# A change to a kernel

A Trainium2 kernel in Tile for eight cores. Each change is traced through the code before it is run; then its result is given, and at the end why.

## The inputs

From the reference program:

~~~python
kernel_name = 'mk_sandwich_d1_jaxref_r8_cbb9bd'
_drawn_inputs = setup_float32
def setup_float32(seed: int=0):
    np.random.seed(seed)
    _w = jnp.asarray
    def _L0_attn_setup():
        import jax, jax.numpy as jnp
        import numpy as np
        B, S, E, H = (2, 256, 512, 32)
        D = E // H
        ROPE_BASE = 10000.0
        MASK_VAL = -66504.0
        def _rope(x, cos, sin):
            x1, x2 = jnp.split(x, 2, axis=-1)
            return jnp.concatenate([x1 * cos - x2 * sin, x2 * cos + x1 * sin], axis=-1)
        key = jax.random.key(0)
        k1, k2, k3, k4, k5 = jax.random.split(key, 5)
        return {'hidden_states': jax.random.normal(k1, (B, S, E), dtype=jnp.float32), 'qkv_w': jax.random.normal(k2, (E, 3 * E), dtype=jnp.float32) * 0.02, 'qkv_b': jax.random.normal(k3, (3 * E,), dtype=jnp.float32) * 0.02, 'out_w': jax.random.normal(k4, (E, E), dtype=jnp.float32) * 0.02, 'out_b': jax.random.normal(k5, (E,), dtype=jnp.float32) * 0.02}
    _L0_attn_in = _L0_attn_setup()
    def _L0_ffn_setup():
        import jax, jax.numpy as jnp
        import numpy as np
        H = 512
        I = 256
        E = 16
        TOPK = 4
        SI = 256
        key = jax.random.key(0)
        ks = jax.random.split(key, 9)
        s = 0.02
        return {'hidden_states': jax.random.normal(ks[0], (2, 256, H), dtype=jnp.float32), 'gate_w': jax.random.normal(ks[1], (E, H), dtype=jnp.float32) * s, 'bias': jnp.zeros((E,), dtype=jnp.float32), 'Wg': jax.random.normal(ks[2], (E, I, H), dtype=jnp.float32) * s, 'Wu': jax.random.normal(ks[3], (E, I, H), dtype=jnp.float32) * s, 'Wd': jax.random.normal(ks[4], (E, H, I), dtype=jnp.float32) * s, 'Sg': jax.random.normal(ks[5], (SI, H), dtype=jnp.float32) * s, 'Su': jax.random.normal(ks[6], (SI, H), dtype=jnp.float32) * s, 'Sd': jax.random.normal(ks[7], (H, SI), dtype=jnp.float32) * s}
    _L0_ffn_in = _L0_ffn_setup()
    _d = {'L0_attn_hidden_states': _L0_attn_in['hidden_states'], 'L0_attn_qkv_w': _L0_attn_in['qkv_w'], 'L0_attn_qkv_b': _L0_attn_in['qkv_b'], 'L0_attn_out_w': _L0_attn_in['out_w'], 'L0_attn_out_b': _L0_attn_in['out_b'], 'L0_ffn_gate_w': _L0_ffn_in['gate_w'], 'L0_ffn_bias': _L0_ffn_in['bias'], 'L0_ffn_Wg': _L0_ffn_in['Wg'], 'L0_ffn_Wu': _L0_ffn_in['Wu'], 'L0_ffn_Wd': _L0_ffn_in['Wd'], 'L0_ffn_Sg': _L0_ffn_in['Sg'], 'L0_ffn_Su': _L0_ffn_in['Su'], 'L0_ffn_Sd': _L0_ffn_in['Sd']}
    _x0 = _d['L0_attn_hidden_states']
    _d['L0_attn_hidden_states'] = jax.random.normal(jax.random.fold_in(jax.random.key(0), 1), (2, 512, 512), dtype=_x0.dtype)
    del _x0
    return _d
def setup_float32(seed=0):
    import zlib
    import numpy as np
    out = dict(_drawn_inputs(seed))
    spreads = {'L0_ffn_bias': (0.0, 0.1)}
    factors = {}
    for name, (base, spread) in spreads.items():
        noise = np.random.default_rng([zlib.crc32(name.encode()), seed]).standard_normal(out[name].shape)
        drawn = base * np.exp(spread * noise) if base else spread * noise
        out[name] = jnp.asarray(drawn.astype(out[name].dtype))
    for name, factor in factors.items():
        out[name] = (out[name] * factor).astype(out[name].dtype)
    return out
def setup_inputs():
    return {k: jnp.asarray(v).astype(jnp.bfloat16) for k, v in setup_float32(0).items()}
~~~

## The kernel

This version passes the check below. Parts that the changes do not touch are left out, as marked.

~~~python
import numpy as np
import ml_dtypes
from concourse import mybir
import concourse.bass as bass
AF = mybir.ActivationFunctionType
ALU = mybir.AluOpType
AX = mybir.AxisListType
ET = mybir.EngineType
BF = mybir.dt.bfloat16
F32 = mybir.dt.float32
ALL = ("core_a", "core_b", "hbm")
GROUPS = [list(range(8))]
def input_shard_spec():
    return {
        "L0_ffn_Wg": (ALL, None, None),
        "L0_ffn_Wu": (ALL, None, None),
        "L0_ffn_Wd": (ALL, None, None),
        "L0_ffn_Sg": (ALL, None),
        "L0_ffn_Su": (ALL, None),
        "L0_ffn_Sd": (ALL, None),
    }
def _consts():
# ... lines 23 to 46 left out
class Plan:
    LAT = 0.2
    def __init__(self):
        self.steps, self.tags, self.rank, self.filler = [], {}, 1.0, None
    def buf(self, tag, cap=1):
        return {"tag": tag, "cap": cap, "left": 0, "free": 0.0, "taken": False}
    def add(self, eng, dur, fn=None, deps=(), uses=(), alt=None):
        st = {"eng": eng, "dur": dur, "ways": [(eng, dur, fn)] + ([alt] if alt else []), "deps": [d for d in deps if d],
              "uses": list(uses), "end": None, "rank": self.rank, "n": len(self.steps)}
        for u in st["uses"]:
            u["left"] += 1
        self.steps.append(st)
        return st
# ... lines 60 to 74 left out
    def run(self, t0, **over):
# ... lines 76 to 81 left out
        for st in reversed(self.steps):
            prio[st["n"]] = st["dur"] + max([prio[q["n"]] + self.LAT for q in succ.get(st["n"], [])], default=0.0)
        free = {e: t0 for e in ("PE", "ACT", "DVE", "POOL", "DMA", "LD", "SP")}
        free.update(over)
        todo = list(self.steps)
        while todo:
            best, by = None, {}
            for st in todo:
                for way in st["ways"]:
                    t = self.start(st, way[0], free)
                    if t is not None:
                        by.setdefault(way[0], []).append((t, st, way))
            assert by, [q["n"] for q in todo]
            for cand in by.values():
                m = min(c[0] for c in cand)
                c = min((c for c in cand if c[0] <= m + 0.05), key=lambda c: (-c[1]["rank"], -prio[c[1]["n"]], c[1]["n"]))
# ... lines 98 to 111 left out
            if fn:
                fn()
        return max(st["end"] for st in self.steps if st["eng"] != "DMA"), free["DMA"]
def kernel(tc, ins, outs):
    nc = tc.nc
    V, A, P, T = nc.vector, nc.scalar, nc.gpsimd, nc.tensor
# ... lines 118 to 131 left out
    with tc.sbuf_pool(name="w", bufs=1) as wp, tc.sbuf_pool(name="k", bufs=1) as kp, \
# ... lines 133 to 135 left out
        def filler(gap):
            if idle:
                for _ in range(min(12, int(gap / 0.27 + 0.3))):
                    T.matmul(idle["p"], lhsT=still[:, 0:128], rhs=still[:, 0:idle["p"].shape[-1]], start=idle["own"], stop=idle["own"])
        def bigt():
            return big.tile([128, 2, 512], F32, name="bigt")
        def smt(shape=(128, 512), dt=F32, tag=None):
            if tag is None:
                tag = "att%d" % (turns[0] % 2)
                turns[0] += 1
            t = sm.tile([128, 512], F32, name="ps_" + tag, tag=tag, bufs=1)
            v = t[:] if dt == F32 else t[:].bitcast(dt)
            v = v[0:shape[0], 0:int(np.prod(shape[1:]))]
            names = "abc"[:len(shape) - 1]
            if len(names) > 1:
                v = v.rearrange("p (%s) -> p %s" % (" ".join(names), " ".join(names)), **dict(zip(names[1:], shape[2:])))
            return v
        cb = wp.tile([128, 645], BF, name="cb")
        tabp = wp.tile([24, 1152], BF, name="tabp")
        xx = wp.tile([128, 8, 512], BF, name="xx")
        xb, xn = xx[:, 0:4, :], xx[:, 4:8, :]
        wq = wp.tile([128, 4, 3, 128], BF, name="wq")
        bq = wp.tile([1, 3, 128], BF, name="bq")
        wgu = wp.tile([128, 2, 2, 2, 512], BF, name="wgu")
        wgn, wun = wgu[:, 0], wgu[:, 1]
        wdn = wp.tile([128, 2, 4, 256], BF, name="wdn")
        wo = wp.tile([128, 4, 512], BF, name="wo")
        gw = wp.tile([16, 512], BF, name="gw")
        gb = wp.tile([64, 16], BF, name="gb")
        ssn = wp.tile([64, 512], BF, name="ssn")
        sdn = wp.tile([64, 256], BF, name="sdn")
# ... lines 167 to 182 left out
        nc.sync.dma_start(out=sdn[:], in_=Sd[:, :])
        nc.sync.dma_start(out=wo[:], in_=Wo.rearrange("(k p) n -> p k n", p=128))
        nc.sync.dma_start(out=gw[:], in_=gate_w[:, :])
        nc.sync.dma_start(out=gb[:], in_=gbias[:].partition_broadcast(64))
        ident = cb[:, 0:128]
        spread = (cb[:, 128:256], cb[:, 384:512])
        turn = (cb[:, 256:384], cb[:, 512:640])
        ind = cb[:, 640:644]
        tab = wp.tile([128, 2, 512], F32, name="tab")
        neg = wp.tile([128, 1], F32, name="neg")
        ones = wp.tile([1, 128], BF, name="ones")
        row0 = wp.tile([128, 64], BF, name="row0")
        mh = wp.tile([128, 1], F32, name="mh")
        still = wp.tile([128, 512], BF, name="still")
        xnT = wp.tile([128, 4, 512], BF, name="xnT")
        bc = wp.tile([128, 2], F32, name="bc")
        bvb = wp.tile([128, 128], F32, name="bvb")
        qS = [wp.tile([128, 2, 256], BF, name=f"qS{h}") for h in range(2)]
        kF = [wp.tile([128, 2, 256], BF, name=f"kF{h}") for h in range(2)]
        vE = [wp.tile([128, 2, 8, 17], BF, name=f"vE{h}") for h in range(2)]
        ab = wp.tile([128, 2, 2, 2], F32, name="ab")
        abm = wp.tile([128, 2, 2], F32, name="abm")
        gwT = wp.tile([128, 4, 16], BF, name="gwT")
        ms = wp.tile([128, 384], BF, name="ms")
        NU = 5
        units = [(e, nm, ib) for e in range(2) for nm in "gud" for ib in range(2)]
        every = [wp.tile([128, 8, 512], BF, name="all%d%s%d" % u) for u in units]
        alls = wp.tile([128, 8, 384], BF, name="alls")
        fin = wp.tile([128, 8, 512], BF, name="fin")
        crs = [wp.tile([128, 8, 32], BF, name=f"cr{h}") for h in range(2)]
        cT = [wp.tile([128, 8, 32], BF, name=f"cT{h}") for h in range(2)]
        WA = {u: t_ for u, t_ in zip(units, every)}
        mine = {}
        for n, (e, nm, ib) in enumerate(units):
            if e == 0:
                m = xb[:, ib, :] if nm == "d" else wp.tile([128, 512], BF, name=f"m{nm}{ib}")[:]
# ... lines 219 to 226 left out
        def gather_unit(n):
            dst, src = (alls, ms[:]) if n == 12 else (every[n], mine[n])
            inc = main.remote_dma_broadcast_einops(dst[:], src, remote_sem=main.sems[n], local_sem=main.sems[17],
                                                   repeat="R p c -> S p R c")
            main.wait_inc(main.sems[n], inc, acquire=[dst[:]])
        def send(hf):
            inc = main.remote_dma_broadcast_einops(crs[hf][:], cT[hf][:], remote_sem=main.sems[13 + hf], rearrange="R p S c -> S p R c")
            main.wait_inc(main.sems[13 + hf], inc, acquire=[crs[hf][:]])
        def all_left():
            main.wait_inc(main.sems[17], 13 * nc.gpsimd.remote_dma_broadcast_local_sem_inc,
                          acquire_for_writing=[mine[n] for n in range(12)] + [ms[:]], block_collective=True)
        def blocks_of(hf, ti):
            if ti == 0:
                return [(0, 0, 256), (1, 256, 256)]
            return [(2 * hf, 0, 256 * hf), (2 * hf + 1, 256, 256 * hf + 128)]
        def score_tile(hf, pr, ti):
            hb, r0 = pr // 2, 64 * (pr % 2)
            ps = bigt()
            for j, c, q0 in blocks_of(hf, ti):
                for u in range(2):
                    r = r0 + 32 * u
                    q_ = q0 - 256 * hf
                    T.matmul(ps[:, u, c:c + 256 - q_], lhsT=kF[j // 2][r:r + 32, hb, 128 * (j % 2):128 * (j % 2) + 128],
                             rhs=qS[hf][r:r + 32, hb, q_:256], start=True, stop=True)
            return ps
        def exp_tile(hf, ps, ti, pts, name=None):
            blocks = blocks_of(hf, ti)
            w = blocks[-1][1] + 256 * hf + 256 - blocks[-1][2]
            pt = dp.tile([128, 2, 512], BF, name=name or ("ptd" if ti else "pto"))
            A.activation(out=pt[:, :, 0:w], in_=ps[:, :, 0:w], func=AF.Exp)
            for j, c, q0 in blocks:
                pts[j] = (pt, c, q0)
        def mask_tile(hf, pts):
            dg = pts[2 * hf][0][:].rearrange("p u (a c) -> p u a c", c=256)[:, :, :, 0:128]
            P.affine_select(out=dg, in_=dg, pattern=[[0, 2], [0, 2], [1, 128]], compare_op=ALU.is_ge, fill=0.0, base=0,
                            channel_multiplier=-1)
        def weigh(hf, pr, pts, tag=None):
            pv = smt((128, 2, 2, 17), tag=tag)
            for u in range(2):
                for i in range(2):
                    nj = 2 * hf + i + 1
                    for j in range(nj):
                        pt, c, q0 = pts[j]
                        c += 256 * hf + 128 * i - q0
                        T.matmul(pv[:, i, u, :], lhsT=pt[:, u, c:c + 128], rhs=vE[j // 2][:, j % 2, 2 * pr + u, :],
                                 start=(j == 0), stop=(j == nj - 1))
            return pv
        def normalize(hf, pr, pv, cx):
            rc = dp.tile([128, 2, 2], F32, name="rc")
            V.reciprocal(out=rc[:], in_=pv[:, :, :, 16])
            V.tensor_tensor(out=cx[:, :, 2 * pr:2 * pr + 2, :], in0=pv[:, :, :, 0:16],
                            in1=rc[:].unsqueeze(3).to_broadcast([128, 2, 2, 16]), op=ALU.mult)
        def context(hf):
            return dp.tile([128, 2, 8, 16], BF, name=f"cx{hf}", bufs=1)
        def turn_context(cx):
            cps = smt((128, 2, 128), BF, tag="att0")
            for i in range(2):
                T.transpose(cps[:, i, :], cx[:, i, :, :].rearrange("p h c -> p (h c)"), ident)
            return cps
        def copy_context(hf, cps):
            V.tensor_copy(out=cT[hf][:], in_=cps[:].rearrange("p i (s c) -> p (i s) c", c=32))
        def attention_again():
            mx = wp.tile([128, 4, 256], BF, name="mx", tag="wq")
            V.memset(mx[:], 0.0)
            mask = wp.tile([128, 128], BF, name="mask", tag="still2")
# ... lines 292 to 294 left out
            for i in range(4):
                n = 128 * (i + 1)
                for pr in range(4):
# ... lines 298 to 304 left out
                    for u in range(2):
                        T.matmul(ps[:, u, 128 * i:n], lhsT=ident, rhs=mask[:], start=False, stop=True)
                    c0 = 64 * pr + 16
                    V.tensor_reduce(out=mx[:, i, c0:c0 + 33:32], in_=ps[:, :, 0:n], axis=AX.X, op=ALU.max)
            pm = bigt()
            for hb in range(2):
# ... lines 311 to 313 left out
            for h in range(2):
                V.tensor_tensor(out=qS[h][:], in0=pm[:, :, 256 * h:256 * h + 256], in1=qS[h][:], op=ALU.add)
            cx = context(0)
            for pr in range(4):
# ... lines 318 to 322 left out
        def unit(S, B, n, tag, done, loaded=True):
# ... lines 324 to 330 left out
            def turn_it():
                h["p"] = smt((128, 4, 128), BF, tag=tag)
                for k in range(4):
                    T.transpose(h["p"][:, k, :], srcs[k], ident)
# ... lines 335 to 341 left out
            dst = mine[n].rearrange("p (k c) -> p k c", c=128)
            return S("ACT", 0.5, lambda: A.copy(out=dst, in_=h["p"][:]), [st] + after, [b_],
                     alt=("DVE", 0.35, lambda: V.tensor_copy(out=dst, in_=h["p"][:])))
        oki = wp.tile([1, 1], mybir.dt.int32, name="oki")
        with tc.manual_schedule(engines={ET.PE, ET.Activation, ET.DVE, ET.Pool}):
            pl = Plan()
            pl.filler = filler
            S, B = pl.add, pl.buf
            def evac(dst, src, dep, b_, act, dve):
                return S("ACT", act, lambda: A.copy(out=dst, in_=src()), [dep], [b_],
                         alt=("DVE", dve, lambda: V.tensor_copy(out=dst, in_=src())))
            pl.rank = 6
            ld = {}
            prev = None
            for nm, d in (("cb", 2.4), ("x0", 0.8), ("x1", 0.47), ("x2", 0.47), ("x3", 0.47), ("bq", 0.3), ("wk", 0.73), ("wq", 0.73),
                          ("wv", 0.73), ("g0", 0.8), ("u0", 0.8), ("d0", 0.8), ("g1", 0.8), ("u1", 0.8), ("d1", 0.8), ("s", 0.3),
                          ("wo", 1.6), ("gw", 0.1)):
                prev = ld[nm] = S("LD", d, None, [prev])
            def consts():
                V.memset(ones[:], 1.0)
                V.memset(mh[:], -0.5)
                V.memset(still[:], 0.0)
            c0 = S("DVE", 0.5, consts)
            h0 = {}
            def warm_up():
                h0["w"] = smt(tag="tok")
                for _ in range(8):
                    T.matmul(h0["w"][:], lhsT=still[:, 0:128], rhs=still[:], start=True, stop=True)
            def warm_more():
                for _ in range(5):
                    T.matmul(h0["w"][:], lhsT=still[:, 0:128], rhs=still[:], start=True, stop=True)
            b_w = B("tok")
            wu = S("PE", 2.9, warm_up, [c0], [b_w])
            def consts2():
                for h in range(2):
                    V.memset(vE[h][:], 1.0)
                V.memset(row0[:], 0.0)
                V.memset(row0[0:1, :], 1.0)
            pl.rank = 5
            c2 = S("DVE", 0.8, consts2, [c0])
            ng = S("DVE", 0.1, lambda: V.tensor_copy(out=neg[:], in_=cb[:, 644:645]), [ld["cb"]])
            bt_ = B("big", 2)
            def tabs():
                h0["t"] = bigt()
                for c in range(2):
                    T.matmul(h0["t"][:, c, :], lhsT=tabp[:, 1024:1152], rhs=tabp[:, 512 * c:512 * c + 512], start=True, stop=True)
            tb0 = S("PE", 0.9, tabs, [ld["cb"], wu], [bt_])
            S("PE", 1.5, warm_more, [tb0], [b_w])
            tbc = [S("ACT", 0.65, lambda h=h: A.copy(out=tab[:, :, 256 * h:256 * h + 256], in_=h0["t"][:, :, 256 * h:256 * h + 256]),
                     [tb0], [bt_]) for h in range(2)]
            pl.rank = 6
            xT, flips = [], []
            for q in range(4):
                pl.rank = (6, 5.8)[q // 2]
                st, mv = kp.tile([128, 6], F32, name=f"l{q}_st"), kp.tile([128, 2], F32, name=f"l{q}_mv")
                rs, ve = kp.tile([128, 1], F32, name=f"l{q}_rs"), kp.tile([128, 1], F32, name=f"l{q}_ve")
                s1 = S("DVE", 0.6, lambda q=q, st=st: V.bn_stats(out=st[:], in_=xb[:, q, :]), [ld[f"x{q}"]])
                s2 = S("DVE", 0.07, lambda st=st, mv=mv: V.bn_aggr(out=mv[:], in_=st[:]), [s1])
                s3 = S("DVE", 0.07, lambda mv=mv, ve=ve: V.tensor_scalar(out=ve[:], in0=mv[:, 1:2], scalar1=1e-5, scalar2=None,
                                                                         op0=ALU.add), [s2])
                s4 = S("POOL", 0.51, lambda rs=rs, ve=ve: P.tensor_tensor(out=rs[:], in0=ve[:], in1=mh[:], op=ALU.pow), [s3, c0])
                s5 = S("DVE", 0.33, lambda q=q, mv=mv, rs=rs: V.tensor_scalar(
                    out=xn[:, q, :], in0=xb[:, q, :], scalar1=mv[:, 0:1], scalar2=rs[:, 0:1], op0=ALU.subtract, op1=ALU.mult), [s4])
                h, tag = {}, ("att0", "att1")[q % 2]
                b_ = B(tag)
                def flip(q=q, h=h, tag=tag):
                    h["p"] = smt((128, 4, 128), BF, tag=tag)
                    for e in range(4):
                        T.transpose(h["p"][:, e, :], xn[:, q, 128 * e:128 * e + 128], ident)
                s6 = S("PE", 0.3, flip, [s5, ld["cb"]], [b_])
                flips.append(s6)
                xT.append(evac(xnT[:, :, 128 * q:128 * q + 128], lambda h=h: h["p"][:], s6, b_, 0.5, 0.35))
            pl.rank = 6
            b_ = B("tok")
            def bias():
                h0["b"] = smt((128, 130), tag="tok")
                for s in range(2):
                    T.matmul(h0["b"][:, s:s + 1], lhsT=bq[:, s, :], rhs=ones[:, 0:1], start=True, stop=True)
                T.matmul(h0["b"][:, 2:130], lhsT=ones[:], rhs=bq[:, 2, :], start=True, stop=True)
            def bias_out():
                V.tensor_copy(out=bc[:], in_=h0["b"][:, 0:2])
                V.tensor_copy(out=bvb[:], in_=h0["b"][:, 2:130])
            bi = S("PE", 0.2, bias, [ld["bq"], c0], [b_])
            bo_ = S("DVE", 0.27, bias_out, [bi], [b_])
            rows = {}
            kdone, vs = [], []
            pcs_ = {(s, h): kp.tile([128, 2, 256], BF, name=f"pc{s}{h}") for s in range(2) for h in range(2)}
            for hf in range(2):
                pl.rank = (6, 5.8)[hf]
                for s in (1, 0):
                    b_, hpr = (B("f"), {}) if s else (B("big", 2), {})
                    def proj(i, s=s, hpr=hpr, hf=hf):
                        if i == 0:
                            hpr["p"] = smt((128, 256), tag="f") if s else bigt()[:, 0, 0:256]
                        q = 2 * hf + i
                        for k in range(4):
                            T.matmul(hpr["p"][:, 128 * i:128 * i + 128], lhsT=wq[:, k, s, :], rhs=xnT[:, k, 128 * q:128 * q + 128],
                                     start=(k == 0), stop=(k == 3))
# ... lines 440 to 443 left out
                    def rot(c, s=s, pc=pc, hpr=hpr, hf=hf):
                        V.scalar_tensor_tensor(out=pc[:, c, :], in0=hpr["p"], scalar=bc[:, s:s + 1], in1=tab[:, c, 256 * hf:256 * hf + 256],
                                               op0=ALU.add, op1=ALU.mult)
                    pcs = [S("DVE", 0.4, lambda c=c, f=rot: f(c), [st, bo_, tbc[hf]], [b_]) for c in range(2)]
                    tag = ("f", "tok")[s] if hf else "big"
                    b2, h2 = B(tag, 1 if hf else 2), {}
                    def rope(c, h2=h2, pc=pc, tag=tag):
                        if c == 0:
                            h2["p"] = (smt(tag=tag) if tag != "big" else bigt()[:, 0, :]).rearrange("p (a c) -> p a c", a=2)
                        for hb in range(2):
                            T.matmul(h2["p"][:, hb, :], lhsT=(spread, turn)[c][hb], rhs=pc[:, c, :], start=(c == hb == 0),
                                     stop=(c == hb == 1))
# ... lines 456 to 459 left out
                                        alt=("DVE", 0.6, lambda h2=h2, hf=hf: V.tensor_copy(out=qS[hf][:], in_=h2["p"])))
# ... lines 461 to 465 left out
                for t in (2 * hf, 2 * hf + 1):
                    tag, h = ("att1", "att0")[t % 2], {}
                    b_ = B(tag)
                    def proj_v(t=t, h=h, tag=tag):
                        h["p"] = smt(tag=tag)
                        for k in range(4):
                            T.matmul(h["p"][:, 0:128], lhsT=xnT[:, k, 128 * t:128 * t + 128], rhs=wq[:, k, 2, :], start=(k == 0),
                                     stop=(k == 3))
                    st = S("PE", 0.28, proj_v, [xT[t], ld["wv"]], [b_])
                    vs.append(S("DVE", 0.22, lambda t=t, h=h: V.tensor_tensor(
                        out=vE[t // 2][:, t % 2, :, 0:16], in0=h["p"][:, 0:128].rearrange("p (h c) -> p h c", c=16),
                        in1=bvb[:].rearrange("p (h c) -> p h c", c=16), op=ALU.add), [st, bo_, c2], [b_]))
            pl.rank = 6
            b_ = B("f")
            def scratch():
                idle.update(p=smt(tag="f"), own=True)
# ... lines 482 to 486 left out
            for pr in range(4):
# ... lines 488 to 490 left out
                last = S("PE", 0.42, lambda h=h, pr=pr: h.update(p=score_tile(0, pr, 1)), [rows[1, 0], rows[0, 0], last], [b_])
                ex = S("ACT", 0.72, lambda h=h, pts=pts, pn=pn: exp_tile(0, h["p"], 1, pts, pn), [last], [b_, pb_])
                mk = S("POOL", 0.6, lambda pts=pts: mask_tile(0, pts), [ex], [pb_])
                tag = "att%d" % (pr % 2)
                b_ = B(tag)
# ... lines 496 to 498 left out
            tu = S("PE", 0.15, lambda: h0.update(c=turn_context(cx)), norms, [b_])
            turned = S("DVE", 0.22, lambda: copy_context(0, h0["c"]), [tu], [b_])
            pl.rank = 5.7
            abs_ = [S("DVE", 0.63, lambda s=s, h=h, t_=t_: V.tensor_reduce(out=ab[:, h, s, :], in_=t_[h][:], axis=AX.X, op=ALU.max,
                                                                          apply_absolute_value=True), [rows[s, h]])
                    for h in range(2) for s, t_ in ((1, kF), (0, qS))]
            pb = wp.tile([128, 2], BF, name="pb")
            okh = wp.tile([1, 8], F32, name="okh")
            def product():
                V.tensor_tensor(out=abm[:], in0=ab[:, 0], in1=ab[:, 1], op=ALU.max)
                V.tensor_tensor(out=pb[:], in0=abm[:, 0, :], in1=abm[:, 1, :], op=ALU.mult)
            s1 = S("DVE", 0.15, product, abs_)
            b_ = B("tok")
            def bound():
                h0["bnd"] = smt((1, 8), tag="tok")
                for hb in range(2):
                    T.matmul(h0["bnd"][:, 4 * hb:4 * hb + 4], lhsT=pb[:, hb:hb + 1], rhs=ind, start=True, stop=True)
            s2 = S("PE", 0.1, bound, [s1], [b_])
            s3 = S("DVE", 0.1, lambda: V.tensor_scalar(out=okh[:], in0=h0["bnd"][:], scalar1=60.0, scalar2=None, op0=ALU.is_le), [s2], [b_])
            s4 = S("DVE", 0.1, lambda: V.tensor_reduce(out=oki[:], in_=okh[:], axis=AX.X, op=ALU.min), [s3])
            tps, sent = [], {}
            for n in range(NU):
                pl.rank = 5 if n < 2 else 2
                w = unit(S, B, n, "tok", tps)
                if n < 2:
                    sent[n] = S("DMA", 2.9, None, [S("POOL", 0.1, lambda n=n: gather_unit(n), [w, sent.get(n - 2)]), sent.get(n - 1)])
            bo_s, xo = xn[:, 0, :], xn[0:64, 1:3, :]
            def more():
                nc.sync.dma_start(out=xn[0:1, 0, :], in_=bo.rearrange("(o c) -> o c", o=1))
                xor = x.rearrange("b (h s j) e -> b j h s e", h=2, s=8)
                for b in range(2):
                    for h in range(2):
                        nc.sync.dma_start(out=xn[32 * b:32 * b + 32, 1 + h, :], in_=xor[b, :, h, bass.ds(own, 1), :])
            st = S("POOL", 0.5, lambda: P.memset(bo_s, 0.0), [flips[0]])
            S("SP", 0.1, more, [st] + flips[1:3])
            t_end, d_end = pl.run(8.8, DMA=21.3, ACT=11.0)
            turned_at = turned["end"]
        ok = nc.values_load(oki[:, 0:1], engines=(ET.PE, ET.Activation, ET.DVE, ET.Pool), min_val=0, max_val=1)
        with tc.If(ok == 0):
            attention_again()
        with tc.manual_schedule(engines={ET.PE, ET.Activation, ET.DVE, ET.Pool}):
            pl = Plan()
            pl.filler = filler
            S, B = pl.add, pl.buf
            onesc = kp.tile([128, 64], BF, name="onesc")
            nsgw = kp.tile([64, 16], F32, name="nsgw")
            gbh = kp.tile([64, 16], F32, name="gbh")
            m4 = [kp.tile([64, 8], F32, name=f"m4_{h}") for h in range(2)]
            def gate_consts():
                V.memset(onesc[:], 1.0)
                V.memset(tiny[:], 0.0)
                V.tensor_scalar(out=gbh[:], in0=gb[:], scalar1=0.5, scalar2=None, op0=ALU.add)
                for h in range(2):
                    V.memset(m4[h][:, 4:8], -3e38)
            def gate_sum():
                ps = hold["gs"] = smt((64, 16), tag="tok")
                for k in range(4):
                    T.matmul(ps[:], lhsT=onesc[:], rhs=gwT[:, k, :], start=(k == 0), stop=(k == 3))
            hold = {}
            gs0 = S("DVE", 0.3, gate_consts)
            def evac(dst, src, dep, b_, act, dve):
                return S("ACT", act, lambda: A.copy(out=dst, in_=src()), [dep], [b_],
                         alt=("DVE", dve, lambda: V.tensor_copy(out=dst, in_=src())))
            pl.rank = 6.5
            b_ = B("tok")
            def gate_t():
                hold["g"] = smt((128, 4, 16), BF, tag="tok")
                for k in range(4):
                    T.transpose(hold["g"][:, k, :], gw[:, 128 * k:128 * k + 128], ident[0:16, 0:16])
            st = S("PE", 0.2, gate_t, [], [b_])
            gcp = S("DVE", 0.1, lambda: V.tensor_scalar(out=gwT[:], in0=hold["g"][:], scalar1=0.5, scalar2=None, op0=ALU.mult), [st], [b_])
            b_ = B("tok")
            gsm = S("PE", 0.1, gate_sum, [gs0, gcp], uses=[b_])
            gsum = S("DVE", 0.1, lambda: V.tensor_scalar(out=nsgw[:], in0=hold["gs"][:], scalar1=-1.0, scalar2=None, op0=ALU.mult),
                     [gsm], uses=[b_])
# ... lines 574 to 576 left out
            def unit_s():
                hold["s"] = smt((128, 6, 64), BF, tag="tok")
                for k in range(4):
                    T.transpose(hold["s"][:, k, :], ssn[:, 128 * k:128 * k + 128], ident[0:64, 0:64])
                for ib in range(2):
                    T.transpose(hold["s"][:, 4 + ib, :], sdn[:, 128 * ib:128 * ib + 128], ident[0:64, 0:64])
# ... lines 583 to 586 left out
            pl.rank = 8
            def exchange(fn, dur, deps, before=()):
                st = S("POOL", 0.1, fn, deps)
                return S("DMA", dur, None, [st] + list(before))
            def gather(n):
                arrived[n] = exchange(lambda: gather_unit(n), 2.72 if n < 12 else 2.0,
                                      crd + [arrived.get(n - 2), ready.get(n)] + (ev_s if n == 12 else []), [arrived.get(n - 1)])
# ... lines 594 to 600 left out
            for pr in range(4):
# ... lines 602 to 605 left out
                    sc_ = S("PE", (0.55, 0.42)[ti], lambda h=h, pr=pr, ti=ti: h.update(p=score_tile(1, pr, ti)), [last], uses=[b_])
# ... lines 607 to 609 left out
                exps += es
                mk = S("POOL", 0.6, lambda pts=pts: mask_tile(1, pts), [es[1]], uses=[pb_[1]])
                b_, h = B("att0"), {}
                pv = S("PE", 0.5, lambda h=h, pr=pr, pts=pts: h.update(p=weigh(1, pr, pts, "att0")), [mk, es[0]],
                       uses=[b_] + pb_)
                norms.append(S("DVE", 0.4, lambda h=h, pr=pr: normalize(1, pr, h["p"], cx), [pv], uses=[b_]))
            tiny = kp.tile([1, 1], F32, name="tiny")
            silu_in = S("ACT", 1.4, lambda: A.activation(out=tiny[:], in_=tiny[:], func=AF.Silu), exps + [gs0])
            b_ = B("att0")
            tu = S("PE", 0.15, lambda: hold.update(cps=turn_context(cx)), norms, uses=[b_])
            turned = S("DVE", 0.22, lambda: copy_context(1, hold["cps"]), [tu], uses=[b_])
            crd.append(exchange(lambda: send(1), 0.2, [turned]))
            for n in range(8, 13):
                gather(n)
            def stats(src, name, deps, uses=()):
                p, h = 64, {}
                st, mv = kp.tile([p, 6], F32, name=name + "_st"), kp.tile([p, 2], F32, name=name + "_mv")
                rs, ve = kp.tile([p, 1], F32, name=name + "_rs"), kp.tile([p, 1], F32, name=name + "_ve")
                def bn():
                    V.bn_stats(out=st[:], in_=src())
                    V.bn_aggr(out=mv[:], in_=st[:])
                    V.tensor_scalar(out=ve[:], in0=mv[:, 1:2], scalar1=1e-5, scalar2=None, op0=ALU.add)
                a_ = S("DVE", 1.0, bn, deps, uses=uses)
                return mv, rs, a_, S("POOL", 0.51, lambda: P.tensor_tensor(out=rs[:], in0=ve[:], in1=mh[:p, :], op=ALU.pow), [a_])
            xh, xl, hh = (kp.tile([64, 512], BF, name=n) for n in ("xh", "xl", "hh"))
            def tokens(hf):
                tA, tB = "tok", "att1"
                h, r = {}, {}
                cg = kp.tile([128, 4, 2, 32], BF, name=f"cg{hf}")
                xs = dp.tile([64, 512], F32, name="xs", tag="pc")
                hT, xhT, xlT = (kp.tile([128, 4, 64], BF, name=f"{n}{hf}") for n in ("hT", "xhT", "xlT"))
                nb = kp.tile([64, 1], F32, name=f"nb{hf}")
                cr = crs[hf]
                s_cg = S("DVE", 0.15, lambda: V.tensor_copy(out=cg[:].rearrange("p k b c -> p b k c"),
                                                            in_=cr[:].rearrange("p (b k) c -> p b k c", b=2)), [crd[hf]])
                def y_():
                    y = h["y"] = smt((64, 512), tag=tA)
                    T.matmul(y[:], lhsT=row0[:], rhs=bo_s, start=True, stop=False)
                    for k in range(4):
                        T.matmul(y[:], lhsT=cg[:, k, :, :].rearrange("p b c -> p (b c)"), rhs=wo[:, k, :], start=False, stop=(k == 3))
                by = B(tA)
                s_y = S("PE", 1.3, y_, [s_cg], uses=[by])
                mv, rs, s_a, s_p = stats(lambda: h["y"][:], f"lna{hf}", [s_y], [by])
                s_xs = S("DVE", 0.7, lambda: V.scalar_tensor_tensor(out=xs[:], in0=h["y"][:], scalar=rs[:, 0:1], in1=xo[:, hf, :],
                                                                   op0=ALU.mult, op1=ALU.add), [s_p], uses=[by])
                mv2, rs2, s_a2, s_p2 = stats(lambda: xs[:], f"lnb{hf}", [s_xs])
                s_hh = S("DVE", 0.45, lambda: V.tensor_scalar(out=hh[:], in0=xs[:], scalar1=mv2[:, 0:1], scalar2=rs2[:, 0:1],
                                                             op0=ALU.subtract, op1=ALU.mult), [s_p2])
                def flip(src, dst, tag, eng, deps):
                    q, b_ = {}, B(tag)
                    def pe():
                        q["p"] = smt((128, 4, 64), BF, tag=tag)
                        for k in range(4):
                            T.transpose(q["p"][:, k, :], src[:, 128 * k:128 * k + 128], ident[0:64, 0:64])
                    st = S("PE", 0.2, pe, deps, uses=[b_])
                    if eng == "DVE":
                        return S("DVE", 0.25, lambda: V.tensor_copy(out=dst[:], in_=q["p"][:]), [st], uses=[b_])
                    return evac(dst[:], lambda: q["p"][:], st, b_, 0.3, 0.25)
                s_hT = flip(hh, hT, tA, "DVE", [s_hh])
                s_xh = S("ACT", 0.55, lambda: A.copy(out=xh[:], in_=xs[:]), [s_xs],
                         alt=("DVE", 0.35, lambda: V.tensor_copy(out=xh[:], in_=xs[:])))
                s_xl = S("DVE", 0.6, lambda: V.tensor_tensor(out=xl[:], in0=xs[:], in1=xh[:], op=ALU.subtract), [s_xh])
                s_xhT = flip(xh, xhT, tB, "ACT", [s_xh])
                s_xlT = flip(xl, xlT, tB, "ACT", [s_xl])
                lg0, th, sc, rp, pk = (kp.tile([64, 16], F32, name=f"{n}{hf}") for n in ("lg", "th", "sc", "rp", "pk"))
                m8 = kp.tile([64, 8], F32, name=f"m8{hf}")
                sm4, ri = (kp.tile([64, 1], F32, name=f"{n}{hf}") for n in ("sm4", "ri"))
                cw = kp.tile([64, 16], BF, name=f"cw{hf}")
                cwT = kp.tile([16, 64], BF, name=f"cwT{hf}")
                def lg_():
                    lg = h["lg"] = smt((64, 16), tag=tB)
                    for i, t_ in enumerate((xhT, xlT)):
                        for k in range(4):
                            T.matmul(lg[:], lhsT=t_[:, k, :], rhs=gwT[:, k, :], start=(i == k == 0), stop=(i == 1 and k == 3))
                bl = B(tB)
                s_lg = S("PE", 0.2, lg_, [s_xhT, s_xlT, gcp], uses=[bl])
                s_lm = S("DVE", 0.1, lambda: V.scalar_tensor_tensor(out=lg0[:], in0=nsgw[:], scalar=mv2[:, 0:1], in1=h["lg"][:],
                                                                   op0=ALU.mult, op1=ALU.add), [s_lg, gsum, s_a2], uses=[bl])
                s_th = S("ACT", 0.2, lambda: A.activation(out=th[:], in_=lg0[:], func=AF.Tanh, scale=rs2[:, 0:1]),
                         [s_lm, s_p2])
                def pick():
                    V.scalar_tensor_tensor(out=sc[:], in0=th[:], scalar=0.5, in1=gbh[:], op0=ALU.mult, op1=ALU.add)
                    V.max(out=m8[:], in_=sc[:])
                    V.tensor_copy(out=m4[hf][:, 0:4], in_=m8[:, 0:4])
                    V.reduce_sum(out=sm4[:], in_=m8[:, 0:4], axis=AX.X)
                    V.match_replace(out=rp[:], in_to_replace=m4[hf][:], in_values=sc[:], imm_value=1e30)
                    V.tensor_scalar(out=sm4[:], in0=sm4[:], scalar1=1e-20, scalar2=None, op0=ALU.add)
                    V.scalar_tensor_tensor(out=pk[:], in0=rp[:], scalar=1e29, in1=sc[:], op0=ALU.is_ge, op1=ALU.mult)
                    V.reciprocal(out=ri[:], in_=sm4[:])
                    V.tensor_scalar(out=cw[:], in0=pk[:], scalar1=ri[:, 0:1], scalar2=None, op0=ALU.mult)
                s_pk = S("DVE", 1.4, pick, [s_th, gs0])
                def cp_():
                    h["cp"] = smt((16, 64), BF, tag=tA)
                    T.transpose(h["cp"][:], cw[:], ident[0:64, 0:64])
                bc_ = B(tA)
                s_cp = S("PE", 0.05, cp_, [s_pk], uses=[bc_])
                s_cT = S("DVE", 0.1, lambda: V.tensor_copy(out=cwT[:], in_=h["cp"][:]), [s_cp], uses=[bc_])
                cwb = [wp.tile([128, 4, 2, 64], BF, name=f"cwb{hf}{q}") for q in range(2)]
                done = []
                for q in range(2):
                    tag, w = (tA, tB)[q], {}
                    def bc2(q=q, tag=tag, w=w):
                        w["p"] = smt((128, 8, 64), tag=tag)
                        for e in range(8):
                            ex = 8 * q + e
                            T.matmul(w["p"][:, e, :], lhsT=cb[0:16, ex:ex + 1].to_broadcast([16, 128]), rhs=cwT[:], start=True,
                                     stop=True)
                    def ev(q=q, w=w):
                        (A.copy if q else V.tensor_copy)(out=cwb[q][:].rearrange("p r a c -> p (r a) c"), in_=w["p"][:])
                    bq_ = B(tag)
                    st = S("PE", 0.27, bc2, [s_cT], uses=[bq_])
                    done.append(S(("DVE", "ACT")[q], 0.6, ev, [st], uses=[bq_]))
                s_nb = S("DVE", 0.1, lambda: V.scalar_tensor_tensor(out=nb[:], in0=mv[:, 0:1], scalar=-1.0, in1=rs[:], op0=ALU.mult,
                                                                   op1=ALU.mult), [s_p])
                pl.rank = 1.5
                s_x1 = S("ACT", 0.6, lambda: A.activation(out=xs[:], in_=xs[:], func=AF.Identity, bias=nb[:], scale=1.0),
                         [s_nb, s_hh, s_xl])
                return hT, s_hT, cwb, done, xs, s_x1
            flat = alls[:].rearrange("p r c -> p (r c)")
            def half(hf):
# ... lines 730 to 748 left out
                sums = []
                first = s_cw if hf == 0 else [turned] + s_cw
                def shared():
                    q, b_ = {}, B("big", 2)
                    sls, zs = kp.tile([128, 128], F32, name=f"sls{hf}"), kp.tile([128, 2, 64], BF, name=f"zs{hf}")
                    def pe():
                        ps = q["p"] = bigt()
                        for gu in range(2):
                            for ib in range(2):
                                for k in range(4):
                                    c = 1536 * ib + 6 * gu + k
                                    T.matmul(ps[:, gu, 64 * ib:64 * ib + 64], lhsT=flat[:, c:c + 1525:12], rhs=hT[:, k, :],
                                             start=(k == 0), stop=(k == 3))
                    st = S("PE", 0.53, pe, [s_hT, last, arrived[12]], uses=[b_])
                    sl = S("ACT", 0.3, lambda: A.activation(out=sls[:], in_=q["p"][:, 0, 0:128], func=AF.Silu), [st, silu_in], uses=[b_])
                    zz = S("DVE", 0.2, lambda: V.tensor_tensor(out=zs[:].rearrange("p i c -> p (i c)"), in0=q["p"][:, 1, 0:128],
                                                               in1=sls[:], op=ALU.mult), [sl], uses=[b_])
                    sums.append(S("PE", 0.27, lambda: down(lambda e, ib, hb: flat[:, 768 * hb + 4 + ib:768 * hb + 767 + ib:6],
                                                           lambda e, ib: zs[:, ib, :], 1), [zz] + first, uses=[bf]))
                def group(a, g, e0=0, ne=4, straight=None):
                    q, b_, bs, bt, bz = {}, B("big", 2), B("sl", 2), B("t", 3), B("z", 3)
                    w, sc = 128 * ne, ne / 4
                    def pe(gu, half):
                        if gu == half == 0:
                            q["p"] = bigt()
                        for e in (2 * half, 2 * half + 1):
                            for ib in range(2):
                                w_ = WA[a, "gu"[gu], ib]
                                c = 128 * e + 64 * ib
                                for k in range(4):
                                    T.matmul(q["p"][:, gu, c:c + 64], lhsT=w_[:, 4 * g + e0 + e, 128 * k:128 * k + 128], rhs=hT[:, k, :],
                                             start=(k == 0), stop=(k == 3))
# ... lines 781 to 785 left out
                    def silu():
                        q["s"] = dp.tile([128, 512], BF, name="slb")
                        A.activation(out=q["s"][:, 0:w], in_=q["p"][:, 0, 0:w], func=AF.Silu)
                    sl = S("ACT", 0.15 + 0.4 * sc, silu, [st, silu_in], uses=[b_, bs])
                    def mul():
                        q["t"] = dp.tile([128, 512], BF, name="tb", bufs=3)
                        V.tensor_tensor(out=q["t"][:, 0:w], in0=q["p"][:, 1, 0:w], in1=q["s"][:, 0:w], op=ALU.mult)
                    t_ = S("DVE", 0.1 + 0.5 * sc, mul, [st, sl], uses=[b_, bs, bt])
                    def weight():
                        q["z"] = dp.tile([128, 4, 2, 64], BF, name="z", bufs=3)
                        V.tensor_tensor(out=q["z"][:, 0:ne], in0=q["t"][:, 0:w].rearrange("p (e i c) -> p e i c", e=ne, i=2),
                                        in1=cwb[g][:, e0:e0 + ne, a, :].unsqueeze(2).to_broadcast([128, ne, 2, 64]), op=ALU.mult)
                    z_ = S("DVE", 0.07 + 0.3 * sc, weight, [t_, s_cw[g]], uses=[bt, bz])
                    def rows():
                        n = 4 * g + e0
                        for e in range(ne):
                            for ib in range(2):
                                T.matmul(h["fs"][:], lhsT=q["z"][:, e, ib, :], rhs=WA[a, "d", ib][:, n + e, :], start=False,
                                         stop=(e == ne - 1 and ib == 1))
# ... lines 805 to 823 left out
                def final(mid):
                    fT = kp.tile([128, 4, 64], BF, name=f"fT{hf}")
                    s_f = S("ACT", 0.3, lambda: A.copy(out=fT[:], in_=h["f"][:, 0:4, :]), sums, uses=[bf])
                    bs_ = B("tok")
                    def back():
                        h["fs"] = smt((64, 512), (BF, F32)[hf], tag="tok")
                        for hb in range(4):
                            if hf:
                                T.matmul(h["fs"][:, 128 * hb:128 * hb + 128], lhsT=fT[:, hb, :], rhs=ident, start=(hb == 0), stop=False)
                            else:
                                T.transpose(h["fs"][:, 128 * hb:128 * hb + 128], fT[:, hb, :], ident)
# ... lines 835 to 840 left out
                    def center():
                        h["ft"] = dp.tile([64, 512], F32, name="ft", tag="pto")
                        V.tensor_scalar(out=h["ft"][:], in0=h["fs"][:], scalar1=mv[:, 0:1], scalar2=None, op0=ALU.subtract)
                    def scale():
                        h["ft"] = dp.tile([64, 512], F32, name="ft", tag="pto")
                        A.activation(out=h["ft"][:], in_=h["fs"][:], func=AF.Identity, bias=nf[:], scale=rs[:, 0:1])
                    def add(c):
                        if c == 0:
                            h["x2"] = dp.tile([64, 512], BF, name="x2", tag="ptd")
                        cs = slice(256 * c, 256 * c + 256)
                        V.scalar_tensor_tensor(out=h["x2"][:, cs], in0=h["ft"][:, cs], scalar=rs[:, 0:1], in1=x1[:, cs], op0=ALU.mult,
                                               op1=ALU.add)
                    def add_all():
                        h["x2"] = dp.tile([64, 512], BF, name="x2", tag="ptd")
                        P.tensor_tensor(out=h["x2"][:], in0=h["ft"][:], in1=x1[:], op=ALU.add)
                    def away(sem, c0, c1):
                        part = fin[64 * hf:64 * hf + 64, :, c0:c1]
                        inc = main.remote_dma_broadcast_einops(part, h["x2"][:, c0:c1], remote_sem=main.sems[sem], repeat="R p c -> S p R c")
                        main.wait_inc(main.sems[sem], inc, acquire=[part])
                        o = out.rearrange("b (h r j) e -> b h j r e", h=2, r=8)
                        for b in range(2):
                            (nc.scalar if hf and b else nc.sync).dma_start(out=o[b, hf, :, :, c0:c1], in_=part[32 * b:32 * b + 32, :, :])
# ... lines 863 to 867 left out
                    else:
                        nf = kp.tile([64, 1], F32, name="nf")
                        s_n = S("DVE", 0.1, lambda: V.scalar_tensor_tensor(out=nf[:], in0=mv[:, 0:1], scalar=-1.0, in1=rs[:], op0=ALU.mult,
                                                                          op1=ALU.mult), [s_p])
# ... lines 872 to 882 left out
~~~

## The check

Each version is built for the chip and then run in the instruction-level simulator with its race detector on. The run must end, and the outputs must be finite and agree with the reference within bounds. A version can fail by a data race, a semaphore race, a deadlock, NaN or inf, wrong values, a read of memory that it has not written, or a refusal by the build. The simulator fills memory that was never written with NaN and refuses most reads of bytes that still belong to an earlier tile. Tile gives a tile its slot at its first write; tiles of one tag take their slots in the order in which the code first writes them, while other ready work may be reordered; a deadlock over slots is found when the kernel is built.

## Change 1, to the kernel above

~~~diff
--- before.py
+++ after.py
@@ -192,7 +192,6 @@
         neg = wp.tile([128, 1], F32, name="neg")
         ones = wp.tile([1, 128], BF, name="ones")
         row0 = wp.tile([128, 64], BF, name="row0")
-        mh = wp.tile([128, 1], F32, name="mh")
         still = wp.tile([128, 512], BF, name="still")
         xnT = wp.tile([128, 4, 512], BF, name="xnT")
         bc = wp.tile([128, 2], F32, name="bc")
@@ -359,7 +358,6 @@
                 prev = ld[nm] = S("LD", d, None, [prev])
             def consts():
                 V.memset(ones[:], 1.0)
-                V.memset(mh[:], -0.5)
                 V.memset(still[:], 0.0)
             c0 = S("DVE", 0.5, consts)
             h0 = {}
@@ -394,12 +392,11 @@
             for q in range(4):
                 pl.rank = (6, 5.8)[q // 2]
                 st, mv = kp.tile([128, 6], F32, name=f"l{q}_st"), kp.tile([128, 2], F32, name=f"l{q}_mv")
-                rs, ve = kp.tile([128, 1], F32, name=f"l{q}_rs"), kp.tile([128, 1], F32, name=f"l{q}_ve")
+                rs = kp.tile([128, 1], F32, name=f"l{q}_rs")
                 s1 = S("DVE", 0.6, lambda q=q, st=st: V.bn_stats(out=st[:], in_=xb[:, q, :]), [ld[f"x{q}"]])
                 s2 = S("DVE", 0.07, lambda st=st, mv=mv: V.bn_aggr(out=mv[:], in_=st[:]), [s1])
-                s3 = S("DVE", 0.07, lambda mv=mv, ve=ve: V.tensor_scalar(out=ve[:], in0=mv[:, 1:2], scalar1=1e-5, scalar2=None,
-                                                                         op0=ALU.add), [s2])
-                s4 = S("POOL", 0.51, lambda rs=rs, ve=ve: P.tensor_tensor(out=rs[:], in0=ve[:], in1=mh[:], op=ALU.pow), [s3, c0])
+                s4 = S("POOL", 0.51, lambda rs=rs, mv=mv: P.tensor_scalar(out=rs[:], in0=mv[:, 1:2], scalar1=1e-5, scalar2=-0.5, op0=ALU.add,
+                                                                                    op1=ALU.pow), [s2])
                 s5 = S("DVE", 0.33, lambda q=q, mv=mv, rs=rs: V.tensor_scalar(
                     out=xn[:, q, :], in0=xb[:, q, :], scalar1=mv[:, 0:1], scalar2=rs[:, 0:1], op0=ALU.subtract, op1=ALU.mult), [s4])
                 h, tag = {}, ("att0", "att1")[q % 2]
@@ -624,13 +621,13 @@
             def stats(src, name, deps, uses=()):
                 p, h = 64, {}
                 st, mv = kp.tile([p, 6], F32, name=name + "_st"), kp.tile([p, 2], F32, name=name + "_mv")
-                rs, ve = kp.tile([p, 1], F32, name=name + "_rs"), kp.tile([p, 1], F32, name=name + "_ve")
+                rs = kp.tile([p, 1], F32, name=name + "_rs")
                 def bn():
                     V.bn_stats(out=st[:], in_=src())
                     V.bn_aggr(out=mv[:], in_=st[:])
-                    V.tensor_scalar(out=ve[:], in0=mv[:, 1:2], scalar1=1e-5, scalar2=None, op0=ALU.add)
-                a_ = S("DVE", 1.0, bn, deps, uses=uses)
-                return mv, rs, a_, S("POOL", 0.51, lambda: P.tensor_tensor(out=rs[:], in0=ve[:], in1=mh[:p, :], op=ALU.pow), [a_])
+                a_ = S("DVE", 0.8, bn, deps, uses=uses)
+                return mv, rs, a_, S("POOL", 0.51, lambda: P.tensor_scalar(out=rs[:], in0=mv[:, 1:2], scalar1=1e-5, scalar2=-0.5, op0=ALU.add, op1=ALU.pow), [a_])
+            bias_after = [[], [turned]]
             xh, xl, hh = (kp.tile([64, 512], BF, name=n) for n in ("xh", "xl", "hh"))
             def tokens(hf):
                 tA, tB = "tok", "att1"
@@ -642,13 +639,16 @@
                 cr = crs[hf]
                 s_cg = S("DVE", 0.15, lambda: V.tensor_copy(out=cg[:].rearrange("p k b c -> p b k c"),
                                                             in_=cr[:].rearrange("p (b k) c -> p b k c", b=2)), [crd[hf]])
-                def y_():
+                def y_bias():
                     y = h["y"] = smt((64, 512), tag=tA)
                     T.matmul(y[:], lhsT=row0[:], rhs=bo_s, start=True, stop=False)
+                def y_():
+                    y = h["y"]
                     for k in range(4):
                         T.matmul(y[:], lhsT=cg[:, k, :, :].rearrange("p b c -> p (b c)"), rhs=wo[:, k, :], start=False, stop=(k == 3))
                 by = B(tA)
-                s_y = S("PE", 1.3, y_, [s_cg], uses=[by])
+                s_yb = S("PE", 0.35, y_bias, bias_after[hf], uses=[by])
+                s_y = S("PE", 1.15, y_, [s_cg, s_yb], uses=[by])
                 mv, rs, s_a, s_p = stats(lambda: h["y"][:], f"lna{hf}", [s_y], [by])
                 s_xs = S("DVE", 0.7, lambda: V.scalar_tensor_tensor(out=xs[:], in0=h["y"][:], scalar=rs[:, 0:1], in1=xo[:, hf, :],
                                                                    op0=ALU.mult, op1=ALU.add), [s_p], uses=[by])
~~~

### Trace

1. Hunks in order.
   - Hunk 1 deletes `mh`, a [128, 1] F32 tile of pool `wp`.
   - Hunk 2 deletes its memset in `consts`, so step `c0` still writes `ones` and `still`.
   - Hunk 3 (q = 0..3) drops tiles `l{q}_ve` and step s3. s4 becomes a Pool `tensor_scalar` on `mv[:, 1:2]` with two immediates, and its deps become `[s2]`.
   - Hunk 4 makes the same replacement in `stats`, shortens the planned duration from 1.0 to 0.8, and adds `bias_after = [[], [turned]]`.
   - Hunk 5 splits `y_` into `y_bias` (takes the `tok` bank, one matmul with start=True) and `y_` (four matmuls with start=False). Both use `by`.
   - No semaphore index, shape or pool tag is added.

2. Is any reader of `mh` left? The printed readers were the two `in1=mh` operands, in s4 and in `stats`, and both are replaced. The printed writer, `V.memset(mh[:], -0.5)`, goes with them. `ve` was read only by the same Pool instructions. The left-out parts show no use of either name, and none is assumed.

3. Does s4 still get complete inputs? `bn_aggr` writes `mv` in s2, and s4 depends on s2. Its old dependency on c0 served only `mh`. In `stats`, the Pool step depends on `a_`, whose `bn` ends with `V.bn_aggr(out=mv[:], in_=st[:])`. `mv` is written on the Vector engine and read on Pool, so Tile adds a semaphore for the tracked RAW. Later readers (such as s5, `s_hh`, `s_nb`) only read `mv`, so no new WAR exists.

4. Is the new Pool instruction legal, and is its value the same? Input and output are SBUF F32 [128, 1], or [64, 1] in `stats`, so no PSUM operand reaches Pool, which the Trainium skill's PSUM page forbids. For q = 0 it computes (var + 1e-5) then pow -0.5. The old code formed `ve = var + 1e-5` on the Vector engine and raised it on Pool to `mh = -0.5`. The formula is identical, and the base is positive because a variance is not negative. `ALU.pow` already ran on Pool in the tensor form. The Trainium skill does not say whether Pool's scalar form accepts pow as op1, which leaves a small build risk. Both immediates are plain floats.

5. Is `turned` the right step in `bias_after`? The list is built after `turned = S("DVE", 0.22, lambda: copy_context(1, hold["cps"]), ...)` in the second plan, so entry 1 is a step of the current plan. The first plan's `turned` has been rebound. Entry 0 is empty, so `y_bias` for hf = 0 has no deps.

6. Are the operands of the early `y_bias(0)` written? `row0` is memset to 0 and its row 0 to 1 in `consts2`, in the first plan. `bo_s = xn[:, 0, :]` is memset to 0 by Pool, then row 0 is loaded by `nc.sync.dma_start(out=xn[0:1, 0, :], ...)`. These are emitted in the first plan, before any second-plan step. Tile orders memset, DMA and matmul through tile `xx`. PE may stand waiting on that DMA, but the DMA waits on the memset and earlier flips. No cycle results.

7. Can another matmul disturb the open accumulation in the `tok` bank? After `y_bias`, the bank holds bias with its written bits set, and k = 0..3 then add with start=False and stop at k = 3. The PSUM page says that a later start in the same bank and quadrant would clear the bits. The other printed second-plan closures that allocate `tok` are `gate_t`, `gate_sum`, the flips with tA, `cp_`, `bc2` with q = 0, and `back`; each has a `B("tok")` record, except that the record for `unit_s` is in left-out lines. `by` counts s_yb, s_y, the stats step and s_xs among its uses, so it is held from s_yb until s_xs ends. The filler's printed target is `idle.update(p=smt(tag="f"), own=True)`, another tag and so another bank. Later settings of `idle` are left out.

8. Is `h["y"]` set before `y_` reads it? s_y depends on s_yb, and the plan calls `fn()` in an order that respects deps. `y_bias` allocates and first writes the tile there, so one tile spans both closures.

9. Can holding `tok` longer deadlock?
   - hf = 0: `tok` may be taken near t0, before `gate_t`. It is freed after s_xs(0), which needs s_cg ← crd[0], the send of the first-half context. That context was turned in the first plan using `att0`. The printed gathers depend on `crd`, not the reverse.
   - hf = 1: `tok` is taken after `turned`. Freeing needs crd[1], whose printed dep is `[turned]`. Gathers 8..12 come after it.
   - Between them, steps waiting for `tok` (units, `gate_t`, hT flip, `cp_`) feed s_lg, s_hT, s_pk, s_cT and the gathers. None of these is needed by s_y(0) or s_y(1).
   - The holder also takes no second PSUM tag: s_y, stats, Pool pow and s_xs use only `by`. No hold-and-wait pair appears, and code order is a dependency-respecting total order across engines. How `start` grants buffers is left out.

10. Could the longer hold let a shared buffer be overwritten? `xh`, `xl` and `hh` are single tiles for both halves, and the printed deps do not order s_hh(1) after flip hT(0). If code emission put s_hh(1) before the flip of hf = 0, hT(0) would hold half 1's data, finite but wrong. The flip needs `tok`. Suppose `y_bias(1)` takes `tok` between s_xs(0) and s_hh(0), a window of about 0.8 + 0.51 + 0.45 µs.
   - Then flip hT(0) waits for s_xs(1) to end.
   - s_hh(1) begins only after stats(1) on xs, at least 0.8 + 0.51 µs after s_xs(1).
   - The flip is 0.2 µs, and it is ready once s_hh(0) ends and `tok` is free. It heads the long path through hT to the groups, so its priority is high. It has over 1.3 µs of margin.
   - `xh` and `xl` flip through `att1`, which `by` does not hold. s_xl(0) and the flips of half 0 are ready long before s_xh(1), which follows s_xs(1).
   - The window needs turned(1) to have ended by the time it closes, while crd[0] belongs to the first half and normally comes much earlier. The hazard is remote, though rank values in the left-out lines are not visible.

11. Does the order of the xs tiles change? `xs` of both halves share tag `pc` in `dp`. y_bias(0) is ready from the start and y_bias(1) only after the last attention pair, so xs(0) is still written first in the expected schedule. Other per-half tiles (`cg{hf}`, `nb{hf}`, `lna{hf}_rs`) are distinct.

12. Space falls: `mh` and the `ve` tiles go, and no tile is added. PSUM tags are unchanged.

13. Weighing. The riskiest new access is the early `y_bias` in the `tok` bank, closed by `uses=[by]` on s_yb and s_y together with s_y's dep on s_yb. The arithmetic is unchanged. Residual risks are the scalar pow form on Pool, a reordering around shared `hh`, and left-out users of `mh`. None follows from a printed line, so the forecast is that the version passes.

Verdict before the run: it passes the check (chance of passing: 84 in 100).

### Result

The version was refused by the build.

~~~text
AssertionError: tensor_scalar on nc.gpsimd: op0=add and op1=pow must each be one of bypass, add, subtract, mult, max, min, is_equal, is_gt, is_ge, is_le, is_lt, the Pool engine's TENSOR_SCALAR op set (neuron-cc: NCC_IXCG966 "Instruction engine check failed (Pool)"; a bit-vector op pair is a Vector-engine-only form there, NCC_IBIR766). not_equal and the bit-vector ops run on nc.vector.tensor_scalar; divide, pow, mod and abs_max on neither engine's tensor_scalar
~~~

## Trying a fix

The message refuses a `tensor_scalar` on `nc.gpsimd` with op0=add and op1=pow: pow is outside Pool's TENSOR_SCALAR set. Step 4 named this form only as a small build risk. Two printed places have it: s4, built for q = 0..3, and the Pool step of `stats`. Both came from replacing `P.tensor_tensor(..., in1=mh[:], op=ALU.pow)`, a form that the version before the change built and passed with. The message also bars pow from Vector's `tensor_scalar`, so moving the instruction does not help. A repair has to raise to -0.5 through the tensor form, which needs `mh` and its memset back, and c0 among the deps of s4. The add of 1e-5 is in the allowed set and can stay on Pool, writing `rs`; the `ve` tiles and the Vector adds then stay removed.

~~~diff
--- before.py
+++ after.py
@@ -193,4 +193,5 @@
         ones = wp.tile([1, 128], BF, name="ones")
         row0 = wp.tile([128, 64], BF, name="row0")
+        mh = wp.tile([128, 1], F32, name="mh")
         still = wp.tile([128, 512], BF, name="still")
         xnT = wp.tile([128, 4, 512], BF, name="xnT")
@@ -359,4 +360,5 @@
             def consts():
                 V.memset(ones[:], 1.0)
+                V.memset(mh[:], -0.5)
                 V.memset(still[:], 0.0)
             c0 = S("DVE", 0.5, consts)
@@ -396,6 +398,8 @@
                 s1 = S("DVE", 0.6, lambda q=q, st=st: V.bn_stats(out=st[:], in_=xb[:, q, :]), [ld[f"x{q}"]])
                 s2 = S("DVE", 0.07, lambda st=st, mv=mv: V.bn_aggr(out=mv[:], in_=st[:]), [s1])
-                s4 = S("POOL", 0.51, lambda rs=rs, mv=mv: P.tensor_scalar(out=rs[:], in0=mv[:, 1:2], scalar1=1e-5, scalar2=-0.5, op0=ALU.add,
-                                                                                    op1=ALU.pow), [s2])
+                def root(rs=rs, mv=mv):
+                    P.tensor_scalar(out=rs[:], in0=mv[:, 1:2], scalar1=1e-5, scalar2=None, op0=ALU.add)
+                    P.tensor_tensor(out=rs[:], in0=rs[:], in1=mh[:], op=ALU.pow)
+                s4 = S("POOL", 0.6, root, [s2, c0])
                 s5 = S("DVE", 0.33, lambda q=q, mv=mv, rs=rs: V.tensor_scalar(
                     out=xn[:, q, :], in0=xb[:, q, :], scalar1=mv[:, 0:1], scalar2=rs[:, 0:1], op0=ALU.subtract, op1=ALU.mult), [s4])
@@ -627,5 +631,8 @@
                     V.bn_aggr(out=mv[:], in_=st[:])
                 a_ = S("DVE", 0.8, bn, deps, uses=uses)
-                return mv, rs, a_, S("POOL", 0.51, lambda: P.tensor_scalar(out=rs[:], in0=mv[:, 1:2], scalar1=1e-5, scalar2=-0.5, op0=ALU.add, op1=ALU.pow), [a_])
+                def root():
+                    P.tensor_scalar(out=rs[:], in0=mv[:, 1:2], scalar1=1e-5, scalar2=None, op0=ALU.add)
+                    P.tensor_tensor(out=rs[:], in0=rs[:], in1=mh[:p, :], op=ALU.pow)
+                return mv, rs, a_, S("POOL", 0.6, root, [a_])
             bias_after = [[], [turned]]
             xh, xl, hh = (kp.tile([64, 512], BF, name=n) for n in ("xh", "xl", "hh"))
~~~

Both printed Pool `tensor_scalar` calls now carry only add, and pow runs in the tensor form that built before. `mh` costs one [128, 1] F32 tile again, as in the passing version. The second Pool instruction reads and rewrites `rs` on the same partitions, and Tile orders that pair. The early `y_bias`, which holds the `tok` bank longer, could hide a second fault; its printed dependencies look complete, so a pass is likely. Chance of passing: 82 in 100.

The patched version passed the check.

The run confirms that the build takes a Pool `tensor_scalar` with add alone and `pow` in the tensor form, and that `y_bias` passes with them; the patched version was not run on a chip. The patch cures the fault. The text before the run said that a repair "has to" use the tensor form, which is too strong: a `Sqrt` activation followed by Vector's reciprocal would also give the power -0.5, though no run tried it here. The patch gives up the removal of `mh`, its memset and c0 in the deps of s4, and the single Pool instruction. No other printed place needs mending.

## Why change 1 failed

The deciding rule comes from the build's message, not from a skill page: an ALU op is accepted or refused per instruction form and engine, and both ops of the pair must be in that form's set. Before the change, the lines were protected because the exponent was a tile operand and the add of 1e-5 ran in a separate instruction, so the Pool scalar form was not used for the power.

On a chip. The build refuses this version, so no program exists and nothing reaches a chip.

The trace in hindsight. Step 4 went wrong. It asked the right question and noted that `ALU.pow` "already ran on Pool in the tensor form", but then left the scalar form as "a small build risk". Acceptance of the tensor form says nothing of another instruction's op set. The printed code gave a hint: the first kernel kept a constant tile `mh`, a memset, a `ve` tile and a separate Vector add to reach pow through `tensor_tensor`, where one two-immediate instruction would otherwise have served. That detour, repeated in `stats`, pointed to a restriction, though the op list itself is printed only in the message.

Step 13 then named the `tok` bank access as the riskiest and forecast a pass, with the unproved operand form as a residue. The hazard that step 10 called remote, half 1 overwriting `hh`, was not what stopped the build. The patched version keeps the split of `y_`, and it passed the check.

To carry over. When a change moves an ALU op to another instruction form or another engine, check every op of the new instruction against the op set of that form on that engine; `pow` accepted in the Pool tensor form is refused in the scalar form.
